# A change to a kernel

A Trainium2 kernel in raw Bass. Each change is traced through the code before it is run; then its result is given, and at the end why.

## The reference

~~~python
import numpy as np
import jax
import jax.numpy as jnp
def _softmax(x, axis=-1):
    return jax.nn.softmax(x, axis=axis)
def _gelu(x):
    return jax.nn.gelu(x, approximate=True)
def _silu(x):
    return jax.nn.silu(x)
def _sigmoid(x):
    return jax.nn.sigmoid(x)
def _layernorm(x, axis=-1, eps=1e-05):
    m = jnp.mean(x, axis=axis, keepdims=True)
    v = jnp.var(x, axis=axis, keepdims=True)
    return (x - m) / jnp.sqrt(v + eps)
def _scatter_add(tgt, idx, src, axis=0):
    return tgt.at[idx].add(src)
def _segment_sum(src, seg, n):
    return jax.ops.segment_sum(src, seg, n)
kernel_name = 'mk_adaln_d1_jaxref_r8_e23f24'
def setup_inputs(seed: int=0):
    np.random.seed(seed)
    _w = jnp.asarray
    def _L0_attn_setup():
        import jax, jax.numpy as jnp
        import numpy as np
        HIDDEN = 128
        B, S = (8, 256)
        key = jax.random.key(seed)
        k_in, k_w, k_b = jax.random.split(key, 3)
        inputs = jax.random.normal(k_in, (B, S, HIDDEN), dtype=jnp.float32)
        Wq = jax.random.normal(k_w, (HIDDEN, HIDDEN), dtype=jnp.float32) / np.sqrt(HIDDEN)
        bq = jax.random.normal(k_b, (HIDDEN,), dtype=jnp.float32) * 0.01
        return {'inputs': inputs, 'Wq': Wq, 'bq': bq}
    _L0_attn_in = _L0_attn_setup()
    def _L0_ffn_setup():
        import jax, jax.numpy as jnp
        import numpy as np
        B, S, H, FFN, E = (2, 256, 128, 512, 8)
        key = jax.random.key(seed)
        k0, k1, k2, k3 = jax.random.split(key, 4)
        return {'hidden_states': jax.random.normal(k0, (B, S, H), dtype=jnp.float32), 'Wr': jax.random.normal(k1, (H, E), dtype=jnp.float32) * 0.02, 'br': jnp.zeros((E,), dtype=jnp.float32), 'W1': jax.random.normal(k2, (E, H, FFN), dtype=jnp.float32) * 0.02, 'W2': jax.random.normal(k3, (E, FFN, H), dtype=jnp.float32) * 0.02}
    _L0_ffn_in = _L0_ffn_setup()
    _L0_c = _w((lambda *s: np.random.randn(*s).astype(np.float32) * 0.05)(16, 128))
    _L0_wmod = _w((lambda *s: np.random.randn(*s).astype(np.float32) * 0.05)(128, 6 * 128) * 128 ** (-0.5))
    _d = {'L0_attn_inputs': _L0_attn_in['inputs'], 'L0_attn_Wq': _L0_attn_in['Wq'], 'L0_attn_bq': _L0_attn_in['bq'], 'L0_ffn_Wr': _L0_ffn_in['Wr'], 'L0_ffn_br': _L0_ffn_in['br'], 'L0_ffn_W1': _L0_ffn_in['W1'], 'L0_ffn_W2': _L0_ffn_in['W2'], 'L0_c': _L0_c, 'L0_wmod': _L0_wmod}
    _x0 = _d['L0_attn_inputs']
    _d['L0_attn_inputs'] = jax.random.normal(jax.random.fold_in(jax.random.key(seed), 1), (16, 512, 128), dtype=_x0.dtype)
    del _x0
    return _d
def reference(L0_attn_inputs, L0_attn_Wq, L0_attn_bq, L0_ffn_Wr, L0_ffn_br, L0_ffn_W1, L0_ffn_W2, L0_c, L0_wmod):
    def _L0_attn_ref(inputs, Wq, bq):
        import jax, jax.numpy as jnp
        import numpy as np
        HIDDEN = 128
        B, S = (8, 256)
        Q = jnp.einsum('bsh,hd->bsd', inputs, Wq) + bq
        K = Q
        V = Q
        scale = 1.0 / jnp.sqrt(jnp.float32(HIDDEN))
        scores = jnp.einsum('bqh,bkh->bqk', Q, K) * scale
        probs = jax.nn.softmax(scores, axis=-1)
        out = jnp.einsum('bqk,bkh->bqh', probs, V)
        return out
    def _L0_ffn_ref(hidden_states, Wr, br, W1, W2):
        import jax, jax.numpy as jnp
        import numpy as np
        B, S, H, FFN, E = (2, 256, 128, 512, 8)
        b, s, h = hidden_states.shape
        x = hidden_states.reshape(-1, h)
        route = jax.nn.sigmoid(x @ Wr + br)
        max_prob = jnp.max(route, axis=1, keepdims=True)
        max_ind = jnp.argmax(route, axis=1)
        out = jnp.zeros_like(x)
        n_experts = Wr.shape[1]
        for e in range(n_experts):
            mask = (max_ind == e)[:, None].astype(x.dtype)
            y = jax.nn.gelu(x @ W1[e], approximate=False) @ W2[e]
            out = out + mask * y
        out = out * max_prob
        return out.reshape(b, s, h)
    x = L0_attn_inputs
    mod = (_silu(L0_c) @ L0_wmod).reshape(L0_c.shape[0], 6, 1, -1)
    sa, ca, ga, sb, cb, gb = (mod[:, 0], mod[:, 1], mod[:, 2], mod[:, 3], mod[:, 4], mod[:, 5])
    ga = (2 * (ga >= 0) - 1) * jnp.maximum(jnp.abs(ga), 0.25)
    gb = (2 * (gb >= 0) - 1) * jnp.maximum(jnp.abs(gb), 0.25)
    h = _layernorm(x, axis=-1) * (1 + ca) + sa
    x = x + ga * _L0_attn_ref(h, L0_attn_Wq, L0_attn_bq)
    h = _layernorm(x, axis=-1) * (1 + cb) + sb
    x = x + gb * _L0_ffn_ref(h, L0_ffn_Wr, L0_ffn_br, L0_ffn_W1, L0_ffn_W2)
    return x
_drawn_inputs = setup_inputs
def setup_inputs(seed=0):
    import zlib
    import numpy as np
    out = dict(_drawn_inputs(seed))
    spreads = {'L0_ffn_br': (0.0, 0.8)}
    factors = {'L0_attn_bq': 8.0, 'L0_ffn_Wr': 8.0, 'L0_ffn_W1': 7.475, 'L0_ffn_W2': 7.415}
    for name, (base, spread) in spreads.items():
        noise = np.random.default_rng([zlib.crc32(name.encode()), seed]).standard_normal(out[name].shape)
        drawn = base * np.exp(spread * noise) if base else spread * noise
        out[name] = jnp.asarray(drawn.astype(out[name].dtype))
    for name, factor in factors.items():
        out[name] = (out[name] * factor).astype(out[name].dtype)
    return out
~~~

## The kernel

This version passes the check below. Parts that the changes do not touch are left out, as marked.

~~~python
from collections import namedtuple
from contextlib import ExitStack
import concourse.bass as bass
from concourse import mybir
P = 128
F32 = mybir.dt.float32
F32R = mybir.dt.float32r
BF16 = mybir.dt.bfloat16
I32 = mybir.dt.int32
ALU = mybir.AluOpType
ACT = mybir.ActivationFunctionType
AX_X = mybir.AxisListType.X
EPS = 1e-5
Batch = namedtuple("Batch", "n p h")
def batch_at(i, k):
    return Batch(2 * i + k, k % 2, i + k // 2)
def adaln_block(nc, x_in, Wq, bq, Wr, br, W1, W2, c_in, wmod, out):
    B, S, H = x_in.shape
    E, _, F = W1.shape
    J = S // P
    KF = F // P
# ... lines 22 to 34 stand in the diff
    rows_dram = nc.dram_tensor("sorted_rows", [E * REGION + TOK, ROW], F32).ap()
    gates_dram = nc.dram_tensor("stored_gates", [B, 2 * H], F32).ap()
    x_view = x_in.rearrange("b (p j) h -> b p (j h)", j=J)
    out_rows = out.rearrange("b s h -> (b s) h")
    with ExitStack() as ctx:
        def sb(name, shape, dt=F32):
            return ctx.enter_context(nc.sbuf_tensor(name, shape, dt))
        def sem(name):
            return ctx.enter_context(nc.semaphore(name))
        scores = [ctx.enter_context(nc.psum_tensor(f"scores{n}", [P, 512], F32)) for n in range(2)]
        flipped = [ctx.enter_context(nc.psum_tensor(f"flipped{n}", [P, 512], F32)) for n in range(2)]
        mixed = [ctx.enter_context(nc.psum_tensor(f"mixed{n}", [P, 512], F32)) for n in range(2)]
        side = [ctx.enter_context(nc.psum_tensor(f"side{n}", [P, 512], F32)) for n in range(2)]
# ... lines 48 to 51 left out
        region_i = sb("region_i", [P, E + 1], I32)
        region = sb("region", [P, E + 1])
        order_i = sb("order_i", [P, E], I32)
        order = sb("order", [P, E])
# ... lines 56 to 62 stand in the diff
        br_sb = sb("br_sb", [P, E])
        w1_raw = sb("w1_raw", [P, E * F])
        w1_parts = sb("w1_parts", [P, E, 2, F], F32R)
        up_slot = sb("up_slot", [P, 2, 2, F], F32R)
        down_slot = sb("down_slot", [P, 3, KF, H])
        w2_sb = sb("w2_sb", [P, E * F])
# ... lines 69 to 112 left out
        payload = sb("payload", [P, 2, J, ROW])
# ... lines 114 to 140 left out
        early_weights = sb("early_weights", [1, EARLY], I32)
# ... lines 142 to 150 left out
        base = sb("base", [1, E + 1])
# ... lines 152 to 157 left out
        tile_weights = sb("tile_weights", [1, REST], I32)
        tile_row = sb("tile_row", [1, REST], I32)
        tail_row = sb("tail_row", [1, E], I32)
        rows = sb("rows", [P, RING, 2, ROW])
        y_out = sb("y_out", [P, RING, 2, H])
        f_hi = sb("f_hi", [P, 2, TOK], F32R)
        f_lo = sb("f_lo", [P, 2, TOK], F32R)
        hidden = sb("hidden", [P, 2, KF, TOK])
        tokens = sb("tokens", [P, RING, 2], I32)
        gated = sb("gated", [P, 2, 2, H])
        s_consts = sem("s_consts")
        s_pool = sem("s_pool")
# ... lines 170 to 187 left out
        w2_loaded = sem("w2_loaded")
        w1_split = sem("w1_split")
# ... lines 190 to 203 left out
        v_ready = sem("v_ready")
# ... lines 205 to 238 left out
        early_ready = sem("early_ready")
# ... lines 240 to 242 left out
        tails_filled = sem("tails_filled")
        rows_loaded = [sem(f"rows_loaded{n}") for n in range(RING)]
        f_flipped = sem("f_flipped")
        f_hi_ready = sem("f_hi_ready")
        f_split = sem("f_split")
        up_done = sem("up_done")
        gelu_done = sem("gelu_done")
        up_filled = sem("up_filled")
        down_filled = sem("down_filled")
        down_done = sem("down_done")
        gated_ready = sem("gated_ready")
        tokens_kept = sem("tokens_kept")
        y_ready = sem("y_ready")
        y_scattered = [sem(f"y_scattered{n}") for n in range(RING)]
        def wait(eng, s, value):
            if not isinstance(value, int) or value > 0:
                eng.wait_ge(s, value)
        def wait_apart(eng, s, value):
            if not isinstance(value, int):
                value = eng.to_reg(value)
                eng.wait_ge(x_loaded[0], 16)
# ... lines 264 to 270 stand in the diff
            with eng.Fori(LOOP_FROM, loop_to) as i:
                for k in range(2):
                    slot(i, k)
            for k in range(2 * loop_to, B):
                slot(0, k)
        FFN_FROM, FFN_TO = EARLY // RING, (TILES - 2) // RING
        def ffn_slots(eng, slot, first):
            for k in range(first, RING * FFN_FROM):
                slot(0, k)
            with eng.Fori(FFN_FROM, FFN_TO) as i:
                for k in range(RING):
                    slot(i, k)
            for k in range(RING * FFN_TO, TILES + 1):
                slot(0, k)
        def real_tile(t):
            return not isinstance(t, int) or 0 <= t < TILES
# ... lines 287 to 289 left out
        def _(sp):
            def row(b):
                return slice(b.n, b.n + 1) if isinstance(b.n, int) else bass.ds(b.n, 1)
            def load_x(b):
                if not real(b):
                    return
                wait_apart(sp, xn_ready, b.n - 1)
# ... lines 297 to 299 left out
            def load_x_again(b):
                if not real(b):
                    return
                wait_apart(sp, x1_ready, J * (b.n - 1))
# ... lines 304 to 306 left out
            def load_gate1(b):
                if not real(b):
                    return
                wait_apart(sp, v_ready, b.n - 1)
                sp.dma_start(gate1[:, b.p:b.p + 1, :], gates_dram[row(b), 0:H].unsqueeze(0).to_broadcast([P, 1, H])
                             ).then_inc(gate1_loaded[b.p], 16)
            def load_gate2(b):
                if not real(b):
                    return
                wait_apart(sp, gates_ready, b.n - 1)
                sp.dma_start(gate2[:, b.p:b.p + 1, :], gates_dram[row(b), H:2 * H].unsqueeze(0).to_broadcast([P, 1, H])
                             ).then_inc(gate2_loaded[b.p], 16)
            sp.dma_start(cond[:], c_in).then_inc(cond_loaded, 16)
            sp.dma_start(wmod_sb[:], wmod).then_inc(s_small2, 16)
            for n in range(2):
                load_x(batch_at(0, n))
            sp.wait_ge(s_mod, 1)
            sp.dma_start(gates_dram, gate_rows[:]).then_inc(s_mod_dram, 16)
            sp.wait_ge(s_mod_dram, 16)
            load_gate1(batch_at(0, 0))
            def slot(i, k):
                load_x(batch_at(i, k + 4))
                load_gate1(batch_at(i, k + 3))
                load_gate2(batch_at(i, k))
                load_x_again(batch_at(i, k + 1))
# ... lines 332 to 341 stand in the diff
                wait(sp, y_ready, t - RING + 1)
                first = sp.value_load(early_row[0:1, t:t + 1], min_val=0, max_val=E * REGION)
                sp.dma_start(rows[:, t % RING, :, :], tile_at(first)).then_inc(rows_loaded[t % RING], 16)
            def load(i, k):
                t = RING * i + k
                wait(sp, y_ready, t - RING + 1)
# ... lines 348 to 367 stand in the diff
                sp.wait_ge(scattered[n], 16 * J * (B // 2))
            sp.wait_ge(tails_filled, 16 * (E + 1))
            with sp.Fori(EARLY // RING, TILES // RING) as i:
                for k in range(RING):
# ... lines 372 to 374 left out
            for k in range(RING):
                sp.wait_ge(y_scattered[k], 16 * 2 * ((TILES - k + RING - 1) // RING))
        @block.tensor
        def _(pe):
            pe.wait_ge(s_silu, 1)
            pe.wait_ge(s_consts, 1)
            nc.tensor.transpose(side[0][:, 0:B], silu[:], ident[0:B, 0:B]).then_inc(s_silu_tp, 1)
# ... lines 382 to 391 left out
            def flip_xn(b):
                if not real(b):
                    return
                pe.wait_ge(xn_ready, b.n + 1)
                if isinstance(b.n, int) and b.n == 0:
                    pe.wait_ge(s_dve0, 6)
                wait(pe, v_ready, b.n)
                for j in range(J):
                    last = nc.tensor.transpose(side[1][:, j * P:(j + 1) * P], xn[:, j, :], ident[:])
                last.then_inc(xn_flipped, 1)
            def project(b):
                if not real(b):
                    return
                pe.wait_ge(h_ready, b.n + 1)
                if isinstance(b.n, int) and b.n == 0:
                    pe.wait_ge(s_small, 64)
                nc.tensor.matmul(side[1][:], wq_sb[:], h_t[:], start=True, stop=True).then_inc(q_projected, 1)
            def flip_v(b):
                if not real(b):
                    return
                pe.wait_ge(q_ready, b.n + 1)
                pe.wait_ge(q_hi_ready, b.n + 1)
                for j in range(J):
                    last = nc.tensor.transpose(side[1][:, j * P:(j + 1) * P],
                                               q_t[:, b.p, j * P:(j + 1) * P], ident[:])
                last.then_inc(v_flipped, 1)
            def score(b, j):
# ... lines 419 to 423 left out
                mine = slice(j * P, (j + 1) * P)
# ... lines 425 to 429 left out
            def flip_probs(b, j):
                if not real(b):
                    return
                pe.wait_ge(exp_done, J * b.n + j + 1)
                wait(pe, probs_t_ready, J * b.n + j - 1)
                for k in range(J):
                    last = nc.tensor.transpose(flipped[j % 2][:, k * P:(k + 1) * P],
                                               probs[:, j % 2, k * P:(k + 1) * P], ident[:])
                last.then_inc(probs_flipped, 1)
            def mix(b, j):
                if not real(b):
                    return
                pe.wait_ge(probs_t_ready, J * b.n + j + 1)
                if j == 0:
                    pe.wait_ge(v_ready, b.n + 1)
                wait(pe, x1_ready, J * b.n + j - 1)
                for k in range(J):
                    last = nc.tensor.matmul(mixed[j % 2][:, 0:H], probs_t[:, j % 2, k * P:(k + 1) * P],
                                            v_sb[:, b.p, k, :], start=(k == 0), stop=(k == J - 1))
                last.then_inc(attn_done, 1)
            def flip_xn2(b):
                if not real(b):
                    return
                pe.wait_ge(xn2_ready, b.n + 1)
                if not isinstance(b.n, int) or b.n > 0:
                    pe.wait_ge(place_link, 3 * (b.n - 1) + 1)
                for j in range(J):
                    last = nc.tensor.transpose(side[0][:, j * P:(j + 1) * P], xn2[:, j, :], ident[:])
                last.then_inc(xn2_flipped, 1)
            def router(b):
                if not real(b):
                    return
                pe.wait_ge(h2t_ready, b.n + 1)
                for j in range(J):
                    last = nc.tensor.matmul(side[0][:, j * E:(j + 1) * E], h2_t[:, j * P:(j + 1) * P],
                                            wr_sb[:], start=True, stop=True)
                last.then_inc(logits_ready, 1)
            def flip_h2(b):
                if not real(b):
                    return
                pe.wait_ge(logit_ready, b.n + 1)
                for j in range(J):
                    last = nc.tensor.transpose(side[0][:, j * P:(j + 1) * P], h2_t[:, j * P:(j + 1) * P],
                                               ident[:])
                last.then_inc(h2_flipped, 1)
            def places(b):
# ... lines 476 to 484 left out
                nc.tensor.matmul(o, ones[:], seen[:].unsqueeze(1).to_broadcast([P, J, E]),
                                 start=False, stop=False)
                for d in range(1, J):
# ... lines 488 to 520 stand in the diff
                last.then_inc(f_flipped, 1)
            def up(i, k):
                t = RING * i + k
                if not real_tile(t):
                    return
                pe.wait_ge(f_split, t + 1)
# ... lines 527 to 532 stand in the diff
                    bank = (scores, flipped)[k % 2][f // 2]
                    o = bank[:, (f % 2) * TOK:(f % 2 + 1) * TOK]
                    hi = up_slot[:, k % 2, 0, f * P:(f + 1) * P]
                    lo = up_slot[:, k % 2, 1, f * P:(f + 1) * P]
# ... lines 537 to 539 left out
                    if f % 2 == 1:
                        last.then_inc(up_done, 1)
            def down(i, k):
# ... lines 543 to 545 left out
                pe.wait_ge(gelu_done, 2 * (t + 1))
                pe.wait_ge(down_filled, t + 1)
                if isinstance(t, int) and t == 0:
                    pe.wait_ge(x1_ready, B * J)
                wait(pe, gated_ready, t - 1)
                for u in range(2):
                    for f in range(KF):
                        last = nc.tensor.matmul(mixed[k % 2][:, u * H:(u + 1) * H],
# ... lines 554 to 578 stand in the diff
        @block.scalar
        def _(act):
            act.wait_ge(cond_loaded, 16)
# ... lines 582 to 585 left out
            act.dma_start(br_sb[:], br.rearrange("(a e) -> a e", a=1).to_broadcast([P, E])).then_inc(s_small, 16)
            def normalize1(b):
# ... lines 588 to 591 left out
                wait(act, xn_flipped, b.n)
# ... lines 593 to 596 left out
            def input_t(b):
# ... lines 598 to 602 left out
                wait(act, q_projected, b.n)
# ... lines 604 to 627 left out
            def copy_probs(b, j):
# ... lines 629 to 632 left out
                nc.scalar.activation(probs_t[:, j % 2, :], flipped[j % 2][:], ACT.Copy).then_inc(probs_t_ready, 1)
            def router_input(b):
# ... lines 635 to 637 left out
                wait(act, h2_flipped, b.n)
# ... lines 639 to 641 left out
            def copy_x1(b):
                if not real(b):
                    return
                act.wait_ge(x1_ready, J * b.n + J)
                wait(act, scattered[b.p], 16 * J * b.h)
                nc.scalar.activation(payload[:, b.p, :, ROW_X1:ROW_X1 + H], x1[:, b.p, :, :], ACT.Copy
                                     ).then_inc(x1_copied, 1)
            def ffn_input(b):
# ... lines 650 to 652 left out
                wait(act, scattered[b.p], 16 * J * b.h)
                nc.scalar.activation(payload[:, b.p, :, 0:H], side[0][:].rearrange("p (j h) -> p j h", j=J),
                                     ACT.Copy).then_inc(h2_ready, 1)
# ... lines 656 to 658 left out
                act.wait_ge(logit_ready, b.n + 1)
                nc.scalar.activation(logit_e[:], logit[:], ACT.Exp, scale=-1.0).then_inc(logit_e_ready, 1)
            def split_w1_hi(e):
# ... lines 662 to 667 stand in the diff
                copy_probs(now, 0)
                query(after)
                exps(now, 2)
                copy_probs(now, 1)
                logit_exp(before2)
                copy_x1(before2)
                exps(now, 3)
# ... lines 675 to 680 stand in the diff
                router_input(before)
# ... lines 682 to 720 stand in the diff
                if not real(b):
                    return
                wait_apart(dve, x_loaded[b.p], 16 * (b.h + 1))
# ... lines 724 to 739 left out
            nc.vector.tensor_tensor(silu[:], cond[:], cond_s[:], ALU.mult).then_inc(s_silu, 1)
# ... lines 741 to 743 left out
            nc.vector.tensor_copy(silu_t[:], side[0][:, 0:B]).then_inc(s_silu_t, 1)
# ... lines 745 to 747 left out
            nc.vector.tensor_copy(shift1[:], side[1][:, 0:B]).then_inc(s_dve0, 1)
# ... lines 749 to 794 left out
            def residual(b, j):
# ... lines 796 to 805 left out
            def ln2_stats_of(b, j):
                if not real(b):
                    return
                wait_apart(dve, x1_ready, J * b.n + j + 1)
                nc.vector.bn_stats(stats2[:, b.p, j, :], x1[:, b.p, j, :]).then_inc(ln2_stats, 1)
            def ln2_moments_of(b, j):
                if not real(b):
                    return
                wait_apart(dve, ln2_stats, J * b.n + j + 1)
                nc.vector.bn_aggr(moments2[:, b.p, j, :], stats2[:, b.p, j, :]).then_inc(ln2_moments, 1)
                if j == J - 1:
                    dve.wait_ge(ln2_moments, J * b.n + J)
                    nc.vector.tensor_scalar_add(var2[:, b.p, :], moments2[:, b.p, :, 1], EPS).then_inc(var2_ready, 1)
# ... lines 819 to 838 left out
            def choose(b, part):
# ... lines 840 to 854 left out
                if part == 3:
                    nc.vector.tensor_tensor(ranked[:], at_max[:], order[:].unsqueeze(1).to_broadcast([P, J, E]),
                                            ALU.mult).then_inc(route_link, 1)
# ... lines 858 to 862 left out
            def choose_slots(b, part):
                if not real(b):
                    return
                if part == 0:
                    dve.wait_ge(places_ready, b.n + 1)
                    if isinstance(b.n, int) and b.n == EARLY_AFTER:
                        nc.vector.tensor_copy(early_i[:], side[0][0:1, J * E:J * E + E]).then_inc(early_counted, 1)
# ... lines 870 to 874 left out
                if part == 1:
                    dve.wait_ge(place_link, 3 * b.n + 1)
                    nc.vector.tensor_tensor(placed[:], place[:], mask[:], ALU.mult).then_inc(place_link, 1)
                if part == 2:
                    dve.wait_ge(place_link, 3 * b.n + 3)
                    wait(dve, scattered[b.p], 16 * J * b.h)
                    with nc.allow_low_precision("row numbers below 2^24 are exact"):
# ... lines 882 to 887 stand in the diff
                ins.then_inc(early_link, 1)
                dve.wait_ge(early_link, linked[0])
            def early_plan(part):
# ... lines 891 to 910 left out
                if part == 2:
# ... lines 912 to 915 left out
                                                          ALU.min))
                    nc.vector.tensor_scalar(early_weights[:], early_owner[:], float(E - 1), float(F), ALU.min,
                                            ALU.mult).then_inc(early_ready, 1)
# ... lines 919 to 924 stand in the diff
                ln2_stats_of(before, 2)
                if k >= 0:
                    ln1(after2)
                ln2_moments_of(before, 2)
                if k >= 0:
# ... lines 930 to 935 stand in the diff
                ln2_stats_of(before, 3)
                invert_den(now, 1)
                ln2_moments_of(before, 3)
# ... lines 939 to 949 left out
                choose(before2, 4)
                ln2_moments_of(now, 0)
                choose(before2, 5)
# ... lines 953 to 958 stand in the diff
                choose_slots(before2, 0)
                residual(now, 1)
                invert_den(now, 3)
# ... lines 962 to 971 left out
            def plan(part):
# ... lines 973 to 1003 left out
                if part == 4:
                    step(nc.vector.tensor_reduce(start[:], steps[:], AX_X, ALU.add))
                    nc.vector.tensor_tensor(start[:], start[:], base[:, 0:1].to_broadcast([1, REST]), ALU.add)
                    step(nc.vector.tensor_scalar(tile_weights[:], owner[:], float(E - 1), float(F), ALU.min, ALU.mult))
                    step(nc.vector.scalar_tensor_tensor(start_f[:], tile_no[:, 0:REST], float(TOK), start[:],
# ... lines 1009 to 1085 stand in the diff
            dve.wait_ge(plan_ready, 1)
            ffn_slots(dve, ffn_slot, 9)
        @block.gpsimd
        def _(pool):
            nc.gpsimd.memset(ident[:], 0.0).then_inc(s_pool, 1)
            nc.gpsimd.memset(upper[:], 1.0).then_inc(s_pool, 1)
            nc.gpsimd.memset(ones[:], 1.0)
            nc.gpsimd.memset(neg_half[:], -0.5)
            nc.gpsimd.memset(pad_rows[:], 0.0).then_inc(s_pool, 1)
            pool.wait_ge(s_pool, 3)
            nc.gpsimd.affine_select(out=ident[:], in_=ident[:], compare_op=ALU.not_equal, fill=1.0, base=0,
                                    pattern=[[-1, P]], channel_multiplier=1).then_inc(s_consts, 1)
            nc.gpsimd.affine_select(out=upper[:], in_=upper[:], compare_op=ALU.is_gt, fill=0.0, base=0,
                                    pattern=[[1, P]], channel_multiplier=-1).then_inc(s_consts, 1)
            nc.gpsimd.iota(region_i[:], pattern=[[REGION, E + 1]], base=0, channel_multiplier=0).then_inc(s_consts, 1)
# ... lines 1101 to 1109 stand in the diff
                    return
                pool.wait_ge(var1_ready, b.n + 1)
                nc.gpsimd.tensor_tensor(rstd1[:, b.p, :], var1[:, b.p, :], neg_half[:], ALU.pow
                                        ).then_inc(rstd1_ready, 1)
# ... lines 1114 to 1122 left out
            def gates(b):
# ... lines 1124 to 1134 left out
            def scatter(b):
# ... lines 1136 to 1141 left out
                for j in range(J):
                    c = b.p * J + j
                    nc.gpsimd.indirect_dma_start(
                        rows_dram, bass.IndirectOffsetOnAxis(ap=slots[:, c:c + 1], axis=0),
                        payload[:, b.p, j, :], None).then_inc(scattered[b.p], 16)
            def split_w1_lo(e):
                pool.wait_ge(w1_half, e + 1)
                at = slice(e * F, (e + 1) * F)
                nc.gpsimd.tensor_sub(w1_parts[:, e, 1, :], w1_raw[:, at], w1_parts[:, e, 0, :].bitcast(F32)
                                     ).then_inc(w1_split, 1)
            def slot(i, k):
                before2, before, after2 = batch_at(i, k - 2), batch_at(i, k - 1), batch_at(i, k + 2)
                invert1(after2)
                invert2(before)
                gates(before2)
                for e in W1_SPLITS.get(k, ()) if isinstance(i, int) else ():
                    split_w1_lo(e)
                scatter(before2)
            attention_slots(pool, slot)
            def write_out(i, k):
                t = RING * i + k
                if not real_tile(t):
                    return
                wait_apart(pool, y_ready, t + 1)
                for u in range(2):
                    nc.gpsimd.indirect_dma_start(
                        out_rows, bass.IndirectOffsetOnAxis(ap=tokens[:, k % RING, u:u + 1], axis=0),
                        y_out[:, k % RING, u, :], None, bounds_check=N - 1, oob_is_err=False
# ... lines 1170 to 1178 stand in the diff
    import numpy as _np
    import concourse.bacc as _bacc
    from concourse import mybir as _mybir
# ... lines 1182 to 1193 left out
~~~

## The check

Each version is built for the chip and then run in the instruction-level simulator with its race detector on. The run must end, and the outputs must be finite and agree with the reference within bounds. A version can fail by a data race, a semaphore race, a deadlock, NaN or inf, wrong values, a read of memory that it has not written, or a refusal by the build. The simulator fills memory that was never written with NaN and refuses most reads of bytes that still belong to an earlier tile.

## Change 1, to the kernel above

~~~diff
--- before.py
+++ after.py
@@ -22,13 +22,14 @@
     N = B * S
     SCALE = float(H) ** -0.5
     ROW = 3 * H + 4
-    ROW_X1, ROW_GATE, ROW_ID = H, 2 * H, 3 * H
+    ROW_ID, ROW_X1, ROW_GATE = H, H + 4, 2 * H + 4
+    PAD = H + 4
     TOK = 2 * P
     REGION = N + TOK
     TILES = (N + E * (TOK - 1)) // TOK
     RING = 6
     EARLY = 2 * RING
-    EARLY_AFTER = B - 4
+    EARLY_AFTER = B - 6
     assert (EARLY_AFTER * S - E * (TOK - 1) + TOK - 1) // TOK >= EARLY
     REST = TILES - EARLY
     assert H == P and J == 4 and F == 512
@@ -56,7 +57,7 @@
         token_id = sb("token_id", [P, B * J], I32)
         tile_i = sb("tile_i", [1, TILES], I32)
         tile_no = sb("tile_no", [1, TILES])
-        pad_rows = sb("pad_rows", [P, ROW])
+        pad_rows = sb("pad_rows", [P, PAD])
         wq_sb = sb("wq_sb", [P, H])
         bq_sb = sb("bq_sb", [P, 1])
         wr_sb = sb("wr_sb", [P, E])
@@ -264,7 +265,7 @@
             wait(eng, s, value)
         def real(b):
             return not isinstance(b.n, int) or 0 <= b.n < B
-        LOOP_FROM, LOOP_TO = 1, B // 2 - 1
+        LOOP_FROM, LOOP_TO = 1, B // 2 - 2
         def attention_slots(eng, slot, loop_to=LOOP_TO):
             for k in range(-2, 2 * LOOP_FROM):
                 slot(0, k)
@@ -332,10 +333,9 @@
                 if isinstance(i, int) and k == -1:
                     sp.dma_start(w1_raw[:].rearrange("h (e f) -> h e f", f=F), W1.rearrange("e h f -> h e f")
                                  ).then_inc(w1_loaded, 16)
-                if isinstance(i, int) and k == B - 2:
+                if isinstance(i, int) and k == B - 6:
                     sp.dma_start(w2_sb[:].rearrange("p (e k h) -> p e k h", e=E, k=KF),
                                  W2.rearrange("e (k p) h -> p e k h", p=P)).then_inc(w2_loaded, 16)
-            attention_slots(sp, slot, LOOP_TO - 1)
             def tile_at(first):
                 return rows_dram[bass.ds(first, TOK), :].rearrange("(u p) r -> p u r", p=P)
             def load_early(t):
@@ -348,20 +348,31 @@
                 at = slice(t - EARLY, t - EARLY + 1) if isinstance(t, int) else bass.ds(t - EARLY, 1)
                 first = sp.value_load(tile_row[0:1, at], min_val=0, max_val=E * REGION)
                 sp.dma_start(rows[:, k % RING, :, :], tile_at(first)).then_inc(rows_loaded[k % RING], 16)
+            for k in range(-2, 2 * LOOP_FROM):
+                slot(0, k)
+            with sp.Fori(LOOP_FROM, LOOP_TO - 1) as i:
+                for k in range(2):
+                    slot(i, k)
+            for k in range(2 * (LOOP_TO - 1), B - 2):
+                slot(0, k)
             sp.wait_ge(s_pad0, 2)
-            sp.dma_start(rows_dram[E * REGION:, :].rearrange("(u p) r -> p u r", p=P),
-                         pad_rows[:].unsqueeze(1).to_broadcast([P, 2, ROW])).then_inc(tails_filled, 16)
+            sp.dma_start(rows_dram[E * REGION:, 0:PAD].rearrange("(u p) r -> p u r", p=P),
+                         pad_rows[:].unsqueeze(1).to_broadcast([P, 2, PAD])).then_inc(tails_filled, 16)
             for n in range(2):
                 sp.wait_ge(scattered[n], 16 * J * (EARLY_AFTER // 2))
             sp.wait_ge(early_ready, 1)
-            for t in range(RING + 2):
+            for t in range(RING):
+                load_early(t)
+            for k in range(B - 2, B):
+                slot(0, k)
+            for t in range(RING, RING + 2):
                 load_early(t)
             sp.wait_ge(tails_ready, 1)
-            for e in range(E):
-                first = sp.value_load(tail_row[0:1, e:e + 1], min_val=0, max_val=(E - 1) * REGION + N)
-                sp.dma_start(tile_at(first), pad_rows[:].unsqueeze(1).to_broadcast([P, 2, ROW])
-                             ).then_inc(tails_filled, 16)
             for t in range(RING + 2, EARLY):
+                for e in range(2 * (t - RING - 2), 2 * (t - RING - 1)):
+                    first = sp.value_load(tail_row[0:1, e:e + 1], min_val=0, max_val=(E - 1) * REGION + N)
+                    sp.dma_start(rows_dram[bass.ds(first, TOK), 0:PAD].rearrange("(u p) r -> p u r", p=P),
+                                 pad_rows[:].unsqueeze(1).to_broadcast([P, 2, PAD])).then_inc(tails_filled, 16)
                 load_early(t)
             sp.wait_ge(plan_ready, 1)
             for n in range(2):
@@ -488,33 +499,13 @@
                     last = nc.tensor.matmul(o[:, d:J, :], ones[:], mask[:, 0:J - d, :],
                                             start=False, stop=(d == J - 1))
                 last.then_inc(places_ready, 1)
-            def slot(i, k):
-                before2, before, now, after, after2 = (batch_at(i, k + d) for d in range(-2, 3))
-                score(now, 1)
-                flip_probs(now, 0)
-                mix(before, 3)
-                project(after)
-                score(now, 2)
-                router(before2)
-                flip_probs(now, 1)
-                mix(now, 0)
-                score(now, 3)
-                flip_v(after)
-                flip_h2(before2)
-                flip_probs(now, 2)
-                mix(now, 1)
-                score(after, 0)
-                flip_probs(now, 3)
-                places(before2)
-                mix(now, 2)
-                flip_xn(after2)
-                flip_xn2(before)
-            attention_slots(pe, slot)
             def flip_rows(i, k):
                 t = RING * i + k
                 if not real_tile(t):
                     return
                 pe.wait_ge(rows_loaded[k % RING], 16 * (i + k // RING + 1))
+                if isinstance(t, int) and t == 0:
+                    pe.wait_ge(v_ready, B)
                 wait(pe, f_split, t)
                 for u in range(2):
                     last = nc.tensor.transpose(side[1][:, u * P:(u + 1) * P], rows[:, k % RING, u, 0:H], ident[:])
@@ -527,6 +518,7 @@
                 pe.wait_ge(up_filled, t + 1)
                 if isinstance(t, int) and t == 0:
                     pe.wait_ge(exp_done, B * J)
+                if isinstance(t, int) and t == 1:
                     pe.wait_ge(probs_t_ready, B * J)
                 wait(pe, gelu_done, 2 * (t - 1))
                 for f in range(KF):
@@ -554,25 +546,55 @@
                                                 hidden[:, k % 2, f, u * P:(u + 1) * P],
                                                 down_slot[:, k % 3, f, :], start=(f == 0), stop=(f == KF - 1))
                 last.then_inc(down_done, 1)
+            def slot(i, k):
+                before2, before, now, after, after2 = (batch_at(i, k + d) for d in range(-2, 3))
+                ending = isinstance(i, int) and k == B - 1
+                score(now, 1)
+                flip_probs(now, 0)
+                mix(before, 3)
+                project(after)
+                score(now, 2)
+                router(before2)
+                flip_probs(now, 1)
+                mix(now, 0)
+                score(now, 3)
+                flip_v(after)
+                flip_h2(before2)
+                if ending:
+                    flip_rows(0, 0)
+                flip_probs(now, 2)
+                mix(now, 1)
+                score(after, 0)
+                flip_probs(now, 3)
+                if ending:
+                    up(0, 0)
+                places(before2)
+                mix(now, 2)
+                flip_xn(after2)
+                flip_xn2(before)
+            attention_slots(pe, slot)
             def ffn_slot(i, k):
                 flip_rows(i, k + 2)
                 up(i, k + 1)
                 down(i, k)
             last_but_one, last_one = batch_at(0, B - 2), batch_at(0, B - 1)
+            flip_rows(0, 1)
             mix(last_one, 3)
             router(last_but_one)
-            ffn_slot(0, -2)
+            up(0, 1)
             flip_h2(last_but_one)
-            ffn_slot(0, -1)
+            flip_rows(0, 2)
+            down(0, 0)
             places(last_but_one)
             flip_xn2(last_one)
-            ffn_slot(0, 0)
+            ffn_slot(0, 1)
             router(last_one)
-            ffn_slot(0, 1)
+            ffn_slot(0, 2)
             flip_h2(last_one)
-            ffn_slot(0, 2)
+            flip_rows(0, 5)
+            up(0, 4)
             places(last_one)
-            ffn_slot(0, 3)
+            down(0, 3)
             pe.wait_ge(seen_ready, B + 1)
             nc.tensor.matmul(side[0][:, 0:E], ones[:], seen[:], start=True, stop=True).then_inc(counts_ready, 1)
             ffn_slots(pe, ffn_slot, 4)
@@ -662,6 +684,23 @@
                 act.wait_ge(w1_loaded, 16)
                 at = slice(e * F, (e + 1) * F)
                 nc.scalar.activation(w1_parts[:, e, 0, :], w1_raw[:, at], ACT.Copy).then_inc(w1_half, 1)
+            def split_hi(i, k):
+                t = RING * i + k
+                if not real_tile(t):
+                    return
+                act.wait_ge(f_flipped, t + 1)
+                wait(act, up_done, 2 * (t - 1))
+                nc.scalar.activation(f_hi[:, k % 2, :], side[1][:, 0:TOK], ACT.Copy).then_inc(f_hi_ready, 1)
+            def gelu(i, k):
+                t = RING * i + k
+                if not real_tile(t):
+                    return
+                for half in range(2):
+                    act.wait_ge(up_done, 2 * t + half + 1)
+                    if half == 0:
+                        wait(act, down_done, t - 1)
+                    nc.scalar.activation(hidden[:, k % 2, 2 * half:2 * half + 2, :].rearrange("p f t -> p (f t)"),
+                                         (scores, flipped)[k % 2][half][:], ACT.Gelu).then_inc(gelu_done, 1)
             def slot(i, k):
                 before2, before, now, after, after2 = (batch_at(i, k + d) for d in range(-2, 3))
                 exps(now, 1)
@@ -675,6 +714,8 @@
                 ffn_input(before2)
                 copy_probs(now, 2)
                 normalize1(after2)
+                if isinstance(i, int) and k == B - 1:
+                    split_hi(0, 0)
                 exps(after, 0)
                 copy_probs(now, 3)
                 input_t(after2)
@@ -682,39 +723,26 @@
                 for e in W1_SPLITS.get(k, ()) if isinstance(i, int) else ():
                     split_w1_hi(e)
             attention_slots(act, slot)
-            def split_hi(i, k):
-                t = RING * i + k
-                if not real_tile(t):
-                    return
-                act.wait_ge(f_flipped, t + 1)
-                wait(act, up_done, 2 * (t - 1))
-                nc.scalar.activation(f_hi[:, k % 2, :], side[1][:, 0:TOK], ACT.Copy).then_inc(f_hi_ready, 1)
-            def gelu(i, k):
-                t = RING * i + k
-                if not real_tile(t):
-                    return
-                for half in range(2):
-                    act.wait_ge(up_done, 2 * t + half + 1)
-                    if half == 0:
-                        wait(act, down_done, t - 1)
-                    nc.scalar.activation(hidden[:, k % 2, 2 * half:2 * half + 2, :].rearrange("p f t -> p (f t)"),
-                                         (scores, flipped)[k % 2][half][:], ACT.Gelu).then_inc(gelu_done, 1)
             def ffn_slot(i, k):
                 split_hi(i, k + 2)
                 gelu(i, k + 1)
             last_but_one, last_one = batch_at(0, B - 2), batch_at(0, B - 1)
+            split_hi(0, 1)
             logit_exp(last_but_one)
             copy_x1(last_but_one)
-            ffn_slot(0, -2)
+            gelu(0, 0)
             ffn_input(last_but_one)
-            ffn_slot(0, -1)
+            split_hi(0, 2)
             router_input(last_one)
-            ffn_slot(0, 0)
+            gelu(0, 1)
+            copy_x1(last_one)
+            split_hi(0, 3)
             logit_exp(last_one)
-            copy_x1(last_one)
-            ffn_slot(0, 1)
+            gelu(0, 2)
             ffn_input(last_one)
-            ffn_slots(act, ffn_slot, 2)
+            split_hi(0, 4)
+            gelu(0, 3)
+            ffn_slots(act, ffn_slot, 3)
         @block.vector
         def _(dve):
             def ln1(b):
@@ -882,6 +910,45 @@
                         nc.vector.tensor_reduce(slots[:, b.p * J:(b.p + 1) * J], placed[:], AX_X, ALU.add
                                                 ).then_inc(slots_ready, 1)
                         nc.vector.tensor_tensor(seen[:], seen[:], batch_count[:], ALU.add).then_inc(seen_ready, 1)
+            def fill_slots(i, k):
+                t = RING * i + k
+                if not real_tile(t):
+                    return
+                if isinstance(t, int) and t < EARLY:
+                    mine = early_weights[0:1, t:t + 1]
+                elif isinstance(t, int):
+                    mine = tile_weights[0:1, t - EARLY:t - EARLY + 1]
+                else:
+                    mine = tile_weights[0:1, bass.ds(t - EARLY, 1)]
+                w = dve.value_load(mine, min_val=0, max_val=(E - 1) * F)
+                wait(dve, up_done, 2 * (t - 1))
+                nc.vector.tensor_copy(up_slot[:, k % 2, :, :].rearrange("p s f -> p (s f)"),
+                                      w1_parts[:].rearrange("p e s f -> p (e s f)")[:, bass.ds(w * 2, 2 * F)]
+                                      ).then_inc(up_filled, 1)
+                wait(dve, down_done, t - 2)
+                nc.vector.tensor_copy(down_slot[:, k % 3, :, :].rearrange("p f h -> p (f h)"),
+                                      w2_sb[:, bass.ds(w, F)]).then_inc(down_filled, 1)
+            def split_lo(i, k):
+                t = RING * i + k
+                if not real_tile(t):
+                    return
+                dve.wait_ge(f_hi_ready, t + 1)
+                nc.vector.tensor_sub(f_lo[:, k % 2, :], side[1][:, 0:TOK], f_hi[:, k % 2, :].bitcast(F32)
+                                     ).then_inc(f_split, 1)
+            def finish(i, k):
+                t = RING * i + k
+                if not real_tile(t):
+                    return
+                r = k % RING
+                dve.wait_ge(down_done, t + 1)
+                nc.vector.tensor_tensor(gated[:, k % 2, :, :],
+                                        mixed[k % 2][:, 0:2 * H].rearrange("p (u h) -> p u h", u=2),
+                                        rows[:, r, :, ROW_GATE:ROW_GATE + H], ALU.mult).then_inc(gated_ready, 1)
+                dve.wait_ge(gated_ready, t + 1)
+                wait(dve, y_scattered[r], 16 * 2 * (i + k // RING))
+                nc.vector.tensor_copy(tokens[:, r, :], rows[:, r, :, ROW_ID].bitcast(I32)).then_inc(tokens_kept, 1)
+                nc.vector.tensor_tensor(y_out[:, r, :, :], gated[:, k % 2, :, :],
+                                        rows[:, r, :, ROW_X1:ROW_X1 + H], ALU.add).then_inc(y_ready, 1)
             linked = [0]
             def early_step_of(ins):
                 linked[0] += 1
@@ -919,6 +986,7 @@
             def slot(i, k):
                 before2, before, now, after, after2 = (batch_at(i, k + d) for d in range(-2, 3))
                 planning = isinstance(i, int) and k == EARLY_AFTER + 3
+                ending = isinstance(i, int) and k == B - 1
                 find_max(now, 1)
                 residual(before, 2)
                 invert_den(now, 0)
@@ -930,6 +998,11 @@
                     variance1(after2)
                 if planning:
                     early_plan(0)
+                if ending:
+                    dve.wait_ge(early_ready, 1)
+                    dve.wait_ge(w1_split, E)
+                    dve.wait_ge(w2_loaded, 16)
+                    fill_slots(0, 0)
                 find_max(now, 2)
                 residual(before, 3)
                 add_bias(before2)
@@ -953,6 +1026,8 @@
                 values(after)
                 if planning:
                     early_plan(2)
+                if ending:
+                    split_lo(0, 0)
                 normalize2(before, (0, 1))
                 find_max(after, 0)
                 normalize2(before, (2, 3))
@@ -1009,77 +1084,40 @@
                                                         ALU.mult, ALU.add))
                     nc.vector.tensor_scalar(tile_row[:], start_f[:], float(E * REGION), None, ALU.min
                                             ).then_inc(plan_ready, 1)
-            def fill_slots(i, k):
-                t = RING * i + k
-                if not real_tile(t):
-                    return
-                if isinstance(t, int) and t < EARLY:
-                    mine = early_weights[0:1, t:t + 1]
-                elif isinstance(t, int):
-                    mine = tile_weights[0:1, t - EARLY:t - EARLY + 1]
-                else:
-                    mine = tile_weights[0:1, bass.ds(t - EARLY, 1)]
-                w = dve.value_load(mine, min_val=0, max_val=(E - 1) * F)
-                wait(dve, up_done, 2 * (t - 1))
-                nc.vector.tensor_copy(up_slot[:, k % 2, :, :].rearrange("p s f -> p (s f)"),
-                                      w1_parts[:].rearrange("p e s f -> p (e s f)")[:, bass.ds(w * 2, 2 * F)]
-                                      ).then_inc(up_filled, 1)
-                wait(dve, down_done, t - 2)
-                nc.vector.tensor_copy(down_slot[:, k % 3, :, :].rearrange("p f h -> p (f h)"),
-                                      w2_sb[:, bass.ds(w, F)]).then_inc(down_filled, 1)
-            def split_lo(i, k):
-                t = RING * i + k
-                if not real_tile(t):
-                    return
-                dve.wait_ge(f_hi_ready, t + 1)
-                nc.vector.tensor_sub(f_lo[:, k % 2, :], side[1][:, 0:TOK], f_hi[:, k % 2, :].bitcast(F32)
-                                     ).then_inc(f_split, 1)
-            def finish(i, k):
-                t = RING * i + k
-                if not real_tile(t):
-                    return
-                r = k % RING
-                dve.wait_ge(down_done, t + 1)
-                nc.vector.tensor_tensor(gated[:, k % 2, :, :],
-                                        mixed[k % 2][:, 0:2 * H].rearrange("p (u h) -> p u h", u=2),
-                                        rows[:, r, :, ROW_GATE:ROW_GATE + H], ALU.mult).then_inc(gated_ready, 1)
-                dve.wait_ge(gated_ready, t + 1)
-                wait(dve, y_scattered[r], 16 * 2 * (i + k // RING))
-                nc.vector.tensor_copy(tokens[:, r, :], rows[:, r, :, ROW_ID].bitcast(I32)).then_inc(tokens_kept, 1)
-                nc.vector.tensor_tensor(y_out[:, r, :, :], gated[:, k % 2, :, :],
-                                        rows[:, r, :, ROW_X1:ROW_X1 + H], ALU.add).then_inc(y_ready, 1)
             def ffn_slot(i, k):
                 fill_slots(i, k + 2)
                 split_lo(i, k + 2)
                 finish(i, k - 1)
             last_but_one, last_one = batch_at(0, B - 2), batch_at(0, B - 1)
-            for j in (2, 3):
-                residual(last_one, j)
-                ln2_stats_of(last_one, j)
+            residual(last_one, 2)
+            ln2_stats_of(last_one, 2)
+            fill_slots(0, 1)
+            ln2_moments_of(last_one, 2)
+            split_lo(0, 1)
+            residual(last_one, 3)
+            ln2_stats_of(last_one, 3)
             add_bias(last_but_one)
-            for j in (2, 3):
-                ln2_moments_of(last_one, j)
-            dve.wait_ge(early_ready, 1)
-            dve.wait_ge(w1_split, E)
-            dve.wait_ge(w2_loaded, 16)
-            ffn_slot(0, -2)
+            ln2_moments_of(last_one, 3)
+            fill_slots(0, 2)
             for part in range(6):
                 choose(last_but_one, part)
-            ffn_slot(0, -1)
             normalize2(last_one, (0, 1))
             normalize2(last_one, (2, 3))
             for part in range(3):
                 choose_slots(last_but_one, part)
-            ffn_slot(0, 0)
+            split_lo(0, 2)
+            finish(0, -1)
+            ffn_slot(0, 1)
             add_bias(last_one)
             choose(last_one, 0)
-            ffn_slot(0, 1)
+            ffn_slot(0, 2)
             for part in range(1, 6):
                 choose(last_one, part)
-            ffn_slot(0, 2)
+            fill_slots(0, 5)
             for part in range(3):
                 choose_slots(last_one, part)
-            ffn_slot(0, 3)
+            split_lo(0, 5)
+            finish(0, 2)
             for part in range(5):
                 plan(part)
                 ffn_slot(0, 4 + part)
@@ -1101,9 +1139,9 @@
             nc.gpsimd.iota(order_i[:], pattern=[[-1, E]], base=E, channel_multiplier=0).then_inc(s_consts, 1)
             nc.gpsimd.iota(tile_i[:], pattern=[[1, TILES]], base=0, channel_multiplier=0).then_inc(s_consts, 1)
             nc.gpsimd.iota(token_id[:], pattern=[[S, B], [1, J]], base=0, channel_multiplier=J)
-            nc.gpsimd.iota(pad_rows[:, ROW_ID:ROW].bitcast(I32), pattern=[[0, ROW - ROW_ID]], base=N,
+            nc.gpsimd.iota(pad_rows[:, ROW_ID:PAD].bitcast(I32), pattern=[[0, PAD - ROW_ID]], base=N,
                            channel_multiplier=0).then_inc(s_pad0, 2)
-            nc.gpsimd.memset(payload[:, :, :, ROW_ID:ROW], 0.0).then_inc(s_pool, 1)
+            nc.gpsimd.memset(payload[:, :, :, ROW_ID:PAD], 0.0).then_inc(s_pool, 1)
             pool.wait_ge(s_pool, 4)
             def invert1(b):
                 if not real(b):
@@ -1170,9 +1208,13 @@
                     ).then_inc(y_scattered[k % RING], 16)
             def ffn_slot(i, k):
                 write_out(i, k - 1)
+            last_one = batch_at(0, B - 1)
             slot(0, B)
-            slot(0, B + 1)
-            ffn_slots(pool, ffn_slot, -2)
+            gates(last_one)
+            write_out(0, 0)
+            write_out(0, 1)
+            scatter(last_one)
+            ffn_slots(pool, ffn_slot, 3)
 _INS = ["L0_attn_inputs", "L0_attn_Wq", "L0_attn_bq", "L0_ffn_Wr", "L0_ffn_br", "L0_ffn_W1", "L0_ffn_W2", "L0_c",
         "L0_wmod"]
 def kernel(**inputs):
~~~

### Trace

1. Hunks in order.
- Constants: row layout becomes h2 0:128, id 128:132, x1 132:260, gate 260:388. PAD=132, EARLY_AFTER=10.
- `pad_rows` shrinks to [P,132].
- LOOP_TO becomes 6.
- SP: w2 load moves to k=10, its slots are written out, tiles 0..5 load before slots 14 and 15, and pad and tail DMAs write `0:PAD`, two tails per tile 8..11.
- PE: `flip_rows(0,0)` and `up(0,0)` move into slot 15, with new waits on v_ready and probs_t_ready; the tail order changes.
- ACT: `split_hi(0,0)` moves into slot 15; tail reordered.
- DVE: `fill_slots(0,0)` and `split_lo(0,0)` move into slot 15; tail reordered.
- Pool: iota and memset stop at PAD; tail reordered.

2. Loop bounds. B=16. The engines that use the default bound run Fori 1..5, slots 2..11, then static 12..15. SP runs Fori 1..4, slots 2..9, then static 10..13, then 14 and 15. `k == B - 6` is 10, static on SP. `planning` is k=13, static on DVE. `b.n == EARLY_AFTER` is 10, reached as before2 at k=12, also static.

3. Is the early plan still valid? The assert gives 10*512 - 8*255 + 255 = 3335, and 3335//256 = 13 >= 12. TILES = (8192+2040)//256 = 39. Early tiles are full of tokens of batches 0..9, and SP waits for scattered[n] >= 16*4*5 = 320 on both semaphores, which is exactly those batches.

4. Can SP stall the attention phase? It holds slots 14 and 15 until early_ready, set in DVE slot 13. By SP slot 13 the x loads up to 15, gate1 up to 15, gate2 up to 13 and x_again up to 14 are issued. DVE slot 13 uses nothing beyond these. Tiles 0..5 need y_ready >= t-5 <= 0, so no wait. Slot 14 then loads gate2(14) and x_again(15). No cycle.

5. DVE slot 15 waits for early_ready, `w1_split, E` and w2_loaded before `find_max(now, 2)`. w2 is issued at SP slot 10. The W1_SPLITS table is left out; if it had a key 15, `split_w1_hi` at the end of ACT slot 15 would sit behind `exps(now, 2)`, which needs that find_max, and a cycle would exist. The printed lines do not show the keys, so no verdict rests on it.

6. side[1] in slot 15. `flip_rows(0, 0)` writes columns 0:256 after `pe.wait_ge(v_ready, B)`. Batch 15's values come in DVE slot 14, and batches 16 and 17 are not real, so no other user remains. ACT reads after f_flipped 1, DVE after f_hi_ready 1, and `flip_rows(0,1)` waits for f_split 1. The engines take turns on the bank.

7. scores and flipped. `up(0,0)` uses scores[0] and scores[1] and waits for exp_done 64; the last exps(15,3) precedes ACT's copy_probs(15,2) and split_hi. `up(0,1)` uses flipped and waits for probs_t_ready 64. `down(0,0)` waits for x1_ready 64 before touching mixed[0]. The banks are free when taken.

8. Is there a cycle in slot 15? PE reaches flip_rows with tile 0 loaded by SP. ACT reaches split_hi after copy_probs(15,2), which follows flip_rows in PE and needs nothing from up. DVE reaches split_lo, then up runs, then places(13), which DVE wants only in `choose_slots(before2, 0)` after split_lo. Forward only.

9. Tail, in values. PE: rows1, mix(15,3), router14, up1, h2(14), rows2, down0, places14, xn2(15), [rows3, up2, down1], router15, [rows4, up3, down2], h2(15), rows5, up4, places15, down3. DVE fill2 needs up_done 2; split_lo2 needs split_hi2, before router_input(15) on ACT; fill3 needs up_done 4 and down_done 1. ACT gelu2 (down_done 1, up_done 6) precedes ffn_input(15), so down2 gets gelu_done 6 before h2(15). fill5 needs up_done 8 and down_done 3, both met before places15. Each tile 0..5 occurs once per engine: ACT splits 0,1,2,3,4 then `ffn_slots(..., 3)` gives split 5 and gelu 4; DVE finish 0,1,2 then slot 4 gives 3. Pool writes 0 and 1, then slot 3 writes 2. Counts agree.

10. Reuse of ring rows: load_early(6) needs y_ready 1. Tokens are kept before y_ready in DVE's queue; the copy is not waited on before y_ready, but the same-queue order and adjacent increments are those of the moved function, and DVE is strict FIFO. Pool needs only `y_ready` for tokens as before. Nothing new here.

11. Tails. Eight tail DMAs plus the pad one give 16*9, matching `sp.wait_ge(tails_filled, 16 * (E + 1))`. Tail rows start at the expert's count, early tiles stop below it, so load_early(8..11) and the tails touch different rows.

12. What does a tail write now? `rows_dram[bass.ds(first, TOK), 0:PAD]`: columns 0:132 only. Before, all 388 columns were zeroed or given the id. Who else writes columns 132:388 of a padding row? `scatter` writes only rows named by slots, one for each token, 8192 in all. Rows past the count and rows E*REGION onward get no writer there.

13. Are they read? `tile_at(first)` takes `rows_dram[bass.ds(first, TOK), :]`, all 388 columns, into rows. 39 tiles hold 39*256 = 9984 rows against 8192 tokens, so at least 1792 padding rows are loaded whatever the routing. DRAM bytes never written are NaN here.

14. Does it go on? `finish` multiplies mixed by `rows[..., ROW_GATE:ROW_GATE + H]` and adds `ROW_X1` columns: 0*NaN is NaN in gated and y_out. The id in column 128 is N=8192, and `bounds_check=N - 1, oob_is_err=False` drops those rows, so out stays finite. The values survive only as discarded data. Yet the check names a read of unwritten memory as a failure in itself. The passing code also fills spare id columns of payload that nobody uses, which fits a simulator that objects to such a read.

15. Weighing. Ordering, banks and counts hold in the printed lines; W1_SPLITS is an unseen risk. The certain event on every schedule is a load of at least 1792 rows with 256 unwritten columns each, and a NaN on VectorE after it. If the simulator ignores this in DRAM and the NaN after it, the change passes, because the dropped rows never reach out. The forecast is a failure at the first padded tile's read of unwritten rows_dram, with NaN on the way as its close second.

Verdict before the run: it reads memory that it has not written, or goes out of bounds (chance of passing: 42 in 100).

### Result

The version produced NaN or inf.

~~~text
NonfiniteError: sorted_rows has 23808 nan elements, 23.969072164948454%
~~~

## Trying a fix

Steps 12 and 13 found it. The percentage implies 99328 elements, one 256 by 388 load of `sorted_rows`; 23808 is 93 padding rows times the 256 columns that `0:PAD` leaves unwritten. Full-width pad and tail writes supply them, since `tile_at` reads whole rows.

~~~diff
--- before.py
+++ after.py
@@ -58,5 +58,5 @@
         tile_i = sb("tile_i", [1, TILES], I32)
         tile_no = sb("tile_no", [1, TILES])
-        pad_rows = sb("pad_rows", [P, PAD])
+        pad_rows = sb("pad_rows", [P, ROW])
         wq_sb = sb("wq_sb", [P, H])
         bq_sb = sb("bq_sb", [P, 1])
@@ -357,6 +357,6 @@
                 slot(0, k)
             sp.wait_ge(s_pad0, 2)
-            sp.dma_start(rows_dram[E * REGION:, 0:PAD].rearrange("(u p) r -> p u r", p=P),
-                         pad_rows[:].unsqueeze(1).to_broadcast([P, 2, PAD])).then_inc(tails_filled, 16)
+            sp.dma_start(rows_dram[E * REGION:, :].rearrange("(u p) r -> p u r", p=P),
+                         pad_rows[:].unsqueeze(1).to_broadcast([P, 2, ROW])).then_inc(tails_filled, 16)
             for n in range(2):
                 sp.wait_ge(scattered[n], 16 * J * (EARLY_AFTER // 2))
@@ -372,6 +372,6 @@
                 for e in range(2 * (t - RING - 2), 2 * (t - RING - 1)):
                     first = sp.value_load(tail_row[0:1, e:e + 1], min_val=0, max_val=(E - 1) * REGION + N)
-                    sp.dma_start(rows_dram[bass.ds(first, TOK), 0:PAD].rearrange("(u p) r -> p u r", p=P),
-                                 pad_rows[:].unsqueeze(1).to_broadcast([P, 2, PAD])).then_inc(tails_filled, 16)
+                    sp.dma_start(tile_at(first), pad_rows[:].unsqueeze(1).to_broadcast([P, 2, ROW])
+                                 ).then_inc(tails_filled, 16)
                 load_early(t)
             sp.wait_ge(plan_ready, 1)
~~~

`memset(pad_rows[:], 0.0)` now covers 388 columns, the iota still sets only 128:132, and both kinds of padding write fill whole rows, so no padded tile holds NaN. `pad_rows` regains the size of the passing kernel, and `tails_filled` still reaches 16 * 9. The failing load holds padding, so it follows `plan_ready` and the new early order had run that far. A race or a ring fault in the later tiles remains possible, but the loops there are unchanged. Chance of passing: 88 in 100.

The patched version passed the check.

The pass confirms that full-width padding writes leave no unwritten column in a loaded row; the patched version was not run on a chip. The patch removes the unwritten read that the check forbids and adds no ordering. It fills values that are discarded afterwards, so it changes nothing that reaches `out`. It gives up the narrow padding writes and the smaller `pad_rows`, and keeps the new column order and the earlier tile work. `PAD` now bounds only the id fields in the iota and the payload memset. No hunk was tested alone.

## Why change 1 failed

Rule, from the check's text: memory that was never written is NaN, and a read of it can fail the version. Before the change, `pad_rows` was `[P, ROW]` and both kinds of padding write covered whole rows, the width that `tile_at` loads.

A chip would likely not be harmed (not run). Only columns `0:H` enter the matmuls, `finish` works row by row, and the id N makes `bounds_check=N - 1` drop those rows.

The trace in hindsight. Steps 12 and 13 decided it, and they hold. One detail of step 1 is false: the wait on `probs_t_ready` is not new, since the diff moves it from tile 0 to tile 1; only the wait on `v_ready` is new. Step 7 uses the moved wait correctly.

The result settles step 15's doubt whether the simulator ignores unwritten DRAM: it reports NaN in `sorted_rows`. The message names that tensor, so it does not show step 14's NaN in `gated` and `y_out`. Step 5 rested on the left-out `W1_SPLITS` table; the patched version keeps that schedule, and no cycle arose in its run. Step 10 leaned on queue order; the pass shows that no race was reported there and settles nothing about a chip.

To carry over. When a fill or pad write is narrowed to fewer columns, check that every later load of those rows is narrowed too, or that something else writes the dropped columns before the load. Under this check that holds even where the extra columns are discarded afterwards.
